# A change to a kernel

A Trainium2 kernel in Tile for eight cores. Each change is traced through the code before it is run; then its result is given, and at the end why.

## The reference

~~~python
import numpy as np
import jax
import jax.numpy as jnp
def _softmax(x, axis=-1):
    return jax.nn.softmax(x, axis=axis)
def _gelu(x):
    return jax.nn.gelu(x, approximate=True)
def _silu(x):
    return jax.nn.silu(x)
def _sigmoid(x):
    return jax.nn.sigmoid(x)
def _layernorm(x, axis=-1, eps=1e-05):
    m = jnp.mean(x, axis=axis, keepdims=True)
    v = jnp.var(x, axis=axis, keepdims=True)
    return (x - m) / jnp.sqrt(v + eps)
def _scatter_add(tgt, idx, src, axis=0):
    return tgt.at[idx].add(src)
def _segment_sum(src, seg, n):
    return jax.ops.segment_sum(src, seg, n)
kernel_name = 'mk_adj_preln_d1_adj_r2_899ddf'
def setup_float32(seed: int=0):
    np.random.seed(seed)
    _w = jnp.asarray
    def _rec_inputs():
        import jax
        import jax.numpy as jnp
        _gk = jax.random.key(0)
        x = 7.22e-05 + 1 * jax.random.normal(jax.random.fold_in(_gk, 1), (4096, 512), jnp.float32)
        _a = jax.random.bernoulli(jax.random.fold_in(_gk, 2), 0.000976562, (4096, 4096))
        _af = _a.astype(jnp.float32)
        adj = _af
        return (x, adj)
    x, adj = _rec_inputs()
    def _L0_gnn_setup():
        import jax, jax.numpy as jnp
        import numpy as np
        N = 4096
        D = 512
        key = jax.random.key(0)
        ks = jax.random.split(key, 13)
        w_scale = 1.0 / np.sqrt(D)
        inp = {'query': jax.random.normal(ks[0], (N, D), dtype=jnp.float32), 'key': jax.random.normal(ks[1], (N, D), dtype=jnp.float32), 'value': jax.random.normal(ks[2], (N, D), dtype=jnp.float32), 'adj_matrix': jax.random.randint(ks[3], (N, N), 0, 2).astype(jnp.float32), 'Wq': jax.random.normal(ks[4], (D, D), dtype=jnp.float32) * w_scale, 'bq': jax.random.normal(ks[5], (D,), dtype=jnp.float32) * 0.01, 'Wk': jax.random.normal(ks[6], (D, D), dtype=jnp.float32) * w_scale, 'bk': jax.random.normal(ks[7], (D,), dtype=jnp.float32) * 0.01, 'Wv': jax.random.normal(ks[8], (D, D), dtype=jnp.float32) * w_scale, 'bv': jax.random.normal(ks[9], (D,), dtype=jnp.float32) * 0.01, 'Wm': jax.random.normal(ks[10], (D, D), dtype=jnp.float32) * w_scale, 'bm': jax.random.normal(ks[11], (D,), dtype=jnp.float32) * 0.01}
        return inp
    _L0_gnn_all = _L0_gnn_setup()
    _L0_gnn_in = {k: v for k, v in _L0_gnn_all.items() if k in ('key', 'value', 'Wq', 'bq', 'Wk', 'bk', 'Wv', 'bv', 'Wm', 'bm')}
    del _L0_gnn_all
    return {'x': x, 'adj': adj, 'L0_gnn_key': _L0_gnn_in['key'], 'L0_gnn_value': _L0_gnn_in['value'], 'L0_gnn_Wq': _L0_gnn_in['Wq'], 'L0_gnn_bq': _L0_gnn_in['bq'], 'L0_gnn_Wk': _L0_gnn_in['Wk'], 'L0_gnn_bk': _L0_gnn_in['bk'], 'L0_gnn_Wv': _L0_gnn_in['Wv'], 'L0_gnn_bv': _L0_gnn_in['bv'], 'L0_gnn_Wm': _L0_gnn_in['Wm'], 'L0_gnn_bm': _L0_gnn_in['bm']}
def reference_float32(x, adj, L0_gnn_key, L0_gnn_value, L0_gnn_Wq, L0_gnn_bq, L0_gnn_Wk, L0_gnn_bk, L0_gnn_Wv, L0_gnn_bv, L0_gnn_Wm, L0_gnn_bm):
    import jax
    import jax.numpy as jnp
    def _L0_gnn_ref(query, key, value, adj_matrix, Wq, bq, Wk, bk, Wv, bv, Wm, bm):
        import jax, jax.numpy as jnp
        import numpy as np
        N = 4096
        D = 512
        q = query @ Wq.T + bq
        k = key @ Wk.T + bk
        v = value @ Wv.T + bv
        scale = q.shape[0] ** 0.5
        scores = jnp.einsum('nd,md->nm', q, k) / scale
        adj_scores = scores * adj_matrix
        adj_scores = jnp.where(jnp.abs(adj_scores) < 1e-05, -1000000000.0, adj_scores)
        prob = jax.nn.softmax(adj_scores, axis=-1)
        x = jnp.einsum('nm,md->nd', prob, v)
        return x @ Wm.T + bm
    h = jnp.maximum(_layernorm(x, axis=-1), 0.0)
    x = x + _L0_gnn_ref(h, L0_gnn_key, L0_gnn_value, adj, L0_gnn_Wq, L0_gnn_bq, L0_gnn_Wk, L0_gnn_bk, L0_gnn_Wv, L0_gnn_bv, L0_gnn_Wm, L0_gnn_bm)
    return x
_drawn_inputs = setup_float32
def setup_float32(seed=0):
    import zlib
    import numpy as np
    out = dict(_drawn_inputs(seed))
    spreads = {}
    factors = {'L0_gnn_bq': 45.838, 'L0_gnn_bk': 64.0, 'L0_gnn_bv': 6.794, 'L0_gnn_bm': 6.348}
    for name, (base, spread) in spreads.items():
        noise = np.random.default_rng([zlib.crc32(name.encode()), seed]).standard_normal(out[name].shape)
        drawn = base * np.exp(spread * noise) if base else spread * noise
        out[name] = jnp.asarray(drawn.astype(out[name].dtype))
    for name, factor in factors.items():
        out[name] = (out[name] * factor).astype(out[name].dtype)
    return out
def setup_inputs():
    return {k: jnp.asarray(v).astype(jnp.bfloat16) for k, v in setup_float32(0).items()}
def reference(**inputs):
    out = reference_float32(**{k: v.astype(jnp.float32) for k, v in inputs.items()})
    return jax.tree.map(lambda v: v.astype(jnp.bfloat16), out)
~~~

## The kernel

This version passes the check below.

~~~python
import concourse.bass as bass
from concourse import mybir
from concourse.masks import make_identity
CORES = ("core_a", "core_b", "hbm")
def input_shard_spec():
    return {"x": (CORES, None), "adj": (CORES, None)}
def kernel(tc, ins, outs):
    nc = tc.nc
    bf = mybir.dt.bfloat16
    f32 = mybir.dt.float32
    ALU = mybir.AluOpType
    ACT = mybir.ActivationFunctionType
    P = 128
    N, D = 4096, 512
    NB = 4
    DC = D // P
    W = 1024
    NJ = N // W
    out = outs[0]
    x, adj = ins["x"], ins["adj"]
    key, value = ins["L0_gnn_key"], ins["L0_gnn_value"]
    Wq, bq = ins["L0_gnn_Wq"], ins["L0_gnn_bq"]
    Wk, bk = ins["L0_gnn_Wk"], ins["L0_gnn_bk"]
    Wv, bv = ins["L0_gnn_Wv"], ins["L0_gnn_bv"]
    Wm, bm = ins["L0_gnn_Wm"], ins["L0_gnn_bm"]
    import contextlib
    with contextlib.ExitStack() as st:
        const = st.enter_context(tc.sbuf_pool(name="const", bufs=1))
        work = st.enter_context(tc.sbuf_pool(name="work", bufs=2))
        zpool = st.enter_context(tc.sbuf_pool(name="zpool", bufs=2))
        ps_s = st.enter_context(tc.psum_pool(name="ps_s", bufs=2))
        ps_u = st.enter_context(tc.psum_pool(name="ps_u", bufs=2))
        ps_m = st.enter_context(tc.psum_pool(name="ps_m", bufs=2))
        x_sb = const.tile([P, NB, D], bf, name="x_sb")
        nc.scalar.dma_start(out=x_sb[:], in_=x[:, :].rearrange("(b p) d -> p b d", p=P))
        WqT = const.tile([P, DC, D], bf, name="WqT", tag="wA")
        nc.sync.dma_start_transpose(out=WqT[:], in_=Wq[:, :])
        Wk_sb = const.tile([P, DC, D], bf, name="Wk_sb", tag="wB")
        nc.scalar.dma_start(out=Wk_sb[:], in_=Wk[:, :].rearrange("(c p) d -> p c d", p=P))
        bq_sb = const.tile([P, DC], bf, name="bq_sb")
        bk_sb = const.tile([P, DC], bf, name="bk_sb")
        bv_sb = const.tile([P, DC], bf, name="bv_sb")
        with nc.allow_non_contiguous_dma(reason="bias columns"):
            nc.gpsimd.dma_start(out=bq_sb[:], in_=bq[:].rearrange("(c p) -> p c", p=P))
            nc.gpsimd.dma_start(out=bk_sb[:], in_=bk[:].rearrange("(c p) -> p c", p=P))
            nc.gpsimd.dma_start(out=bv_sb[:], in_=bv[:].rearrange("(c p) -> p c", p=P))
        keyT = []
        adj_sb = [const.tile([P, N], bf, name=f"adj{b}", tag=f"adj{b}") for b in range(NB)]
        for j in range(NJ):
            kt = const.tile([P, DC, W], bf, name=f"keyT{j}")
            nc.sync.dma_start_transpose(out=kt[:], in_=key[j * W:(j + 1) * W, :])
            keyT.append(kt)
        for b in range(NB):
            nc.gpsimd.dma_start(out=adj_sb[b][:], in_=adj[b * P:(b + 1) * P, :])
        val = []
        for j in range(4):
            vt = const.tile([P, 8, D], bf, name=f"val{j}")
            nc.gpsimd.dma_start(out=vt[:], in_=value[j * 1024:(j + 1) * 1024, :].rearrange("(c p) d -> p c d", p=P))
            val.append(vt)
        bm_bc = const.tile([P, D], bf, name="bm_bc")
        nc.gpsimd.dma_start(out=bm_bc[:], in_=bm[:].partition_broadcast(P))
        ident = const.tile([P, P], bf, name="ident")
        make_identity(nc, ident[:])
        stats = const.tile([P, NB, 6], f32, name="stats")
        mv = const.tile([P, NB, 2], f32, name="mv")
        rstd = const.tile([P, NB], f32, name="rstd")
        nmr = const.tile([P, NB], f32, name="nmr")
        for b in range(NB):
            nc.vector.bn_stats(out=stats[:, b, :], in_=x_sb[:, b, :])
            nc.vector.bn_aggr(out=mv[:, b, :], in_=stats[:, b, :])
        eps = const.tile([P, 1], f32, name="eps")
        nc.vector.memset(eps[:], 1e-5)
        nc.scalar.activation(rstd[:], mv[:, :, 1], ACT.Sqrt, bias=eps[:])
        nc.vector.reciprocal(rstd[:], rstd[:])
        nc.vector.scalar_tensor_tensor(out=nmr[:], in0=mv[:, :, 0], scalar=-1.0, in1=rstd[:], op0=ALU.mult, op1=ALU.mult)
        hT = const.tile([P, DC, D], bf, name="hT", tag="hT")
        for b in range(NB):
            h = work.tile([P, D], bf, name="h")
            nc.scalar.activation(h[:], x_sb[:, b, :], ACT.Relu, bias=nmr[:, b:b + 1], scale=rstd[:, b:b + 1])
            pt = ps_m.tile([P, D], bf, name="pt")
            for c in range(DC):
                nc.tensor.transpose(pt[:, c * P:(c + 1) * P], h[:, c * P:(c + 1) * P], ident[:])
            nc.vector.tensor_copy(hT[:, :, b * P:(b + 1) * P], pt[:].rearrange("p (c n) -> p c n", c=DC))
        qT = const.tile([P, DC, D], bf, name="qT")
        for oc in range(DC):
            pq = ps_u.tile([P, D], f32, name="pu")
            for c in range(DC):
                nc.tensor.matmul(pq[:], WqT[:, c, oc * P:(oc + 1) * P], hT[:, c, :], start=c == 0, stop=c == DC - 1)
            nc.vector.tensor_scalar(qT[:, oc, :], pq[:], bq_sb[:, oc:oc + 1], None, op0=ALU.add)
        qkT = const.tile([P, DC, D], bf, name="qkT")
        for kc in range(DC):
            pq = ps_u.tile([P, D], f32, name="pu")
            for c in range(DC):
                nc.tensor.matmul(pq[:], Wk_sb[:, c, kc * P:(kc + 1) * P], qT[:, c, :], start=c == 0, stop=c == DC - 1)
            nc.vector.tensor_scalar(qkT[:, kc, :], pq[:], 1.0 / 64.0, None, op0=ALU.mult)
        cst = const.tile([P, NB], f32, name="cst")
        pc = ps_m.tile([P, NB], f32, name="pt")
        for b in range(NB):
            for c in range(DC):
                nc.tensor.matmul(pc[:, b:b + 1], qT[:, c, b * P:(b + 1) * P], bk_sb[:, c:c + 1], start=c == 0, stop=c == DC - 1)
        nc.vector.tensor_scalar(cst[:], pc[:], 1.0 / 64.0, None, op0=ALU.mult)
        PT = [None] * NB
        zb = [None] * NB
        mx = const.tile([P, NB, NJ], f32, name="mx")
        nm = const.tile([P, NB], f32, name="nm")
        sm = const.tile([P, NB, NJ], f32, name="sm")
        rinv = const.tile([P, NB], f32, name="rinv")
        def scores(b, j):
            if j == 0:
                zb[b] = zpool.tile([P, N], bf, name="zb", bufs=3)
            ps = ps_s.tile([P, W], f32, name="ps")
            for half in range(W // 512):
                for c in range(DC):
                    nc.tensor.matmul(ps[:, half * 512:(half + 1) * 512], qkT[:, c, b * P:(b + 1) * P],
                                     keyT[j][:, c, half * 512:(half + 1) * 512], start=c == 0, stop=c == DC - 1)
            t = work.tile([P, W], bf, name="t")
            nc.vector.scalar_tensor_tensor(out=t[:], in0=ps[:], scalar=cst[:, b:b + 1], in1=adj_sb[b][:, j * W:(j + 1) * W],
                                           op0=ALU.add, op1=ALU.mult)
            a = work.tile([P, W], bf, name="a")
            nc.scalar.activation(a[:], t[:], ACT.Abs)
            nc.vector.tensor_scalar(a[:], a[:], 1e-5, -1e9, op0=ALU.is_lt, op1=ALU.mult)
            nc.vector.tensor_tensor_reduce(out=zb[b][:, j * W:(j + 1) * W], in0=t[:], in1=a[:], scale=1.0,
                                           scalar=-3e38 if j == 0 else mx[:, b, j - 1:j], op0=ALU.add, op1=ALU.max,
                                           accum_out=mx[:, b, j:j + 1])
        def softmax(b):
            nc.vector.tensor_scalar(nm[:, b:b + 1], mx[:, b, NJ - 1:NJ], -1.0, None, op0=ALU.mult)
            PT[b] = zpool.tile([P, N // P, P], bf, name="PT", bufs=3)
            for j in range(NJ):
                p = work.tile([P, W], bf, name="p")
                nc.scalar.activation(p[:], zb[b][:, j * W:(j + 1) * W], ACT.Exp, bias=nm[:, b:b + 1],
                                     accum_out=sm[:, b, j:j + 1])
                nc.sync.dma_start_transpose(out=PT[b][:, j * 8:(j + 1) * 8, :], in_=p[:])
            nc.vector.reduce_sum(rinv[:, b:b + 1], sm[:, b, :], axis=mybir.AxisListType.X)
            nc.vector.reciprocal(rinv[:, b:b + 1], rinv[:, b:b + 1])
        Wv_sb = const.tile([P, DC, D], bf, name="Wv_sb", tag="wB")
        nc.gpsimd.dma_start(out=Wv_sb[:], in_=Wv[:, :].rearrange("(c p) d -> p c d", p=P))
        WmT = const.tile([P, DC, D], bf, name="WmT", tag="hT")
        nc.sync.dma_start_transpose(out=WmT[:], in_=Wm[:, :])
        B = const.tile([P, DC, D], bf, name="B", tag="wA")
        bv_bc = const.tile([P, DC, P], bf, name="bv_bc")
        def fold_out():
            for ic in range(DC):
                pb = ps_u.tile([P, D], f32, name="pu")
                for c in range(DC):
                    nc.tensor.matmul(pb[:], Wv_sb[:, c, ic * P:(ic + 1) * P], WmT[:, c, :], start=c == 0, stop=c == DC - 1)
                nc.scalar.copy(B[:, ic, :], pb[:])
            pb = ps_u.tile([P, D], f32, name="pu")
            for c in range(DC):
                nc.vector.tensor_copy(bv_bc[:, c, :], bv_sb[:, c:c + 1].to_broadcast([P, P]))
                nc.tensor.matmul(pb[:], bv_bc[:, c, :], WmT[:, c, :], start=c == 0, stop=c == DC - 1)
            brow = const.tile([P, D], f32, name="brow")
            nc.vector.tensor_tensor(out=brow[:], in0=pb[:], in1=bm_bc[:], op=ALU.add)
            for b in range(NB):
                nc.gpsimd.tensor_tensor(out=xb[:, b, :], in0=x_sb[:, b, :], in1=brow[:], op=ALU.add)
        xb = const.tile([P, NB, D], f32, name="xb")
        groups = [list(range(8))]
        def attend(b):
            pu = ps_u.tile([P, D], f32, name="pu")
            for m in range(N // P):
                nc.tensor.matmul(pu[:], PT[b][:, m, :], val[m // 8][:, m % 8, :], start=m == 0, stop=m == N // P - 1)
            u = work.tile([P, D], bf, name="u")
            nc.vector.tensor_scalar(u[:], pu[:], rinv[:, b:b + 1], None, op0=ALU.mult)
            pt = ps_m.tile([P, D], bf, name="pt")
            for c in range(DC):
                nc.tensor.transpose(pt[:, c * P:(c + 1) * P], u[:, c * P:(c + 1) * P], ident[:])
            uT = work.tile([P, D], bf, name="uT")
            nc.vector.tensor_copy(uT[:], pt[:])
            po = ps_m.tile([P, D], f32, name="pt")
            for c in range(DC):
                nc.tensor.matmul(po[:], uT[:, c * P:(c + 1) * P], B[:, c, :], start=c == 0, stop=c == DC - 1)
            mine = work.tile([P, D], bf, name="mine")
            nc.vector.tensor_tensor(out=mine[:], in0=po[:], in1=xb[:, b, :], op=ALU.add)
            every = const.tile([P, 8, D], bf, name=f"every{b}", tag=f"adj{b}")
            with tc.collective(replica_groups=groups, shared_outs=[every[:]], sems=1) as cc:
                (recv,) = cc.sems
                inc = cc.remote_dma_broadcast_einops(every[:], mine[:], remote_sem=recv, repeat="R p f -> S p R f")
                cc.wait_inc(recv, inc, acquire=[every[:]])
            nc.scalar.dma_start(out=out[:, :].rearrange("(r b p) f -> b p r f", r=8, p=P)[b], in_=every[:])
        for j in range(NJ):
            for b in range(2):
                scores(b, j)
        softmax(0)
        softmax(1)
        for j in range(NJ):
            scores(2, j)
        softmax(2)
        fold_out()
        attend(0)
        for j in range(NJ):
            scores(3, j)
        softmax(3)
        attend(1)
        attend(2)
        attend(3)
~~~

## The check

Each version is built for the chip and then run in the instruction-level simulator with its race detector on. The run must end, and the outputs must be finite and agree with the reference within bounds. A version can fail by a data race, a semaphore race, a deadlock, NaN or inf, wrong values, a read of memory that it has not written, or a refusal by the build. The simulator fills memory that was never written with NaN and refuses most reads of bytes that still belong to an earlier tile. Tile gives a tile its slot at its first write; tiles of one tag take their slots in the order in which the code first writes them, while other ready work may be reordered; a deadlock over slots is found when the kernel is built.

## Change 1, to the kernel above

~~~diff
--- before.py
+++ after.py
@@ -1,6 +1,8 @@
+import contextlib
+import ml_dtypes
+import numpy as np
 import concourse.bass as bass
 from concourse import mybir
-from concourse.masks import make_identity
 CORES = ("core_a", "core_b", "hbm")
 def input_shard_spec():
     return {"x": (CORES, None), "adj": (CORES, None)}
@@ -10,12 +12,16 @@
     f32 = mybir.dt.float32
     ALU = mybir.AluOpType
     ACT = mybir.ActivationFunctionType
+    ENG = mybir.EngineType
     P = 128
     N, D = 4096, 512
     NB = 4
     DC = D // P
     W = 1024
     NJ = N // W
+    MC = N // P
+    DOWN, UP = 1e-9, 1e9
+    QS = DOWN / 64.0
     out = outs[0]
     x, adj = ins["x"], ins["adj"]
     key, value = ins["L0_gnn_key"], ins["L0_gnn_value"]
@@ -23,172 +29,228 @@
     Wk, bk = ins["L0_gnn_Wk"], ins["L0_gnn_bk"]
     Wv, bv = ins["L0_gnn_Wv"], ins["L0_gnn_bv"]
     Wm, bm = ins["L0_gnn_Wm"], ins["L0_gnn_bm"]
-    import contextlib
+    eye = nc.inline_tensor(np.eye(P, dtype=ml_dtypes.bfloat16), name="eye")
     with contextlib.ExitStack() as st:
         const = st.enter_context(tc.sbuf_pool(name="const", bufs=1))
         work = st.enter_context(tc.sbuf_pool(name="work", bufs=2))
-        zpool = st.enter_context(tc.sbuf_pool(name="zpool", bufs=2))
+        zpool = st.enter_context(tc.sbuf_pool(name="zpool", bufs=3))
         ps_s = st.enter_context(tc.psum_pool(name="ps_s", bufs=2))
         ps_u = st.enter_context(tc.psum_pool(name="ps_u", bufs=2))
         ps_m = st.enter_context(tc.psum_pool(name="ps_m", bufs=2))
-        x_sb = const.tile([P, NB, D], bf, name="x_sb")
-        nc.scalar.dma_start(out=x_sb[:], in_=x[:, :].rearrange("(b p) d -> p b d", p=P))
-        WqT = const.tile([P, DC, D], bf, name="WqT", tag="wA")
-        nc.sync.dma_start_transpose(out=WqT[:], in_=Wq[:, :])
-        Wk_sb = const.tile([P, DC, D], bf, name="Wk_sb", tag="wB")
-        nc.scalar.dma_start(out=Wk_sb[:], in_=Wk[:, :].rearrange("(c p) d -> p c d", p=P))
-        bq_sb = const.tile([P, DC], bf, name="bq_sb")
-        bk_sb = const.tile([P, DC], bf, name="bk_sb")
-        bv_sb = const.tile([P, DC], bf, name="bv_sb")
+        st.enter_context(tc.manual_schedule(engines={ENG.PE, ENG.SP, ENG.Pool}))
+        def ctile(shape, dt, name, tag=None):
+            return const.tile(shape, dt, name=name, tag=tag or name)
+        x_sb = ctile([P, NB, D], bf, "x_sb")
+        xr = x[:, :].rearrange("(b p) d -> p b d", p=P)
+        Wq_sb = ctile([P, DC, D], bf, "Wq_sb", "wA")
+        Wk_sb = ctile([P, DC, D], bf, "Wk_sb", "wB")
+        Wqr = Wq[:, :].rearrange("(c p) d -> p c d", p=P)
+        Wkr = Wk[:, :].rearrange("(c p) d -> p c d", p=P)
+        nc.sync.dma_start(out=x_sb[:, 0:2, :], in_=xr[:, 0:2, :])
+        nc.scalar.dma_start(out=Wk_sb[:, 0:2, :], in_=Wkr[:, 0:2, :])
+        nc.sync.dma_start(out=Wq_sb[:, 0:2, :], in_=Wqr[:, 0:2, :])
+        nc.scalar.dma_start(out=Wk_sb[:, 2:4, :], in_=Wkr[:, 2:4, :])
+        nc.sync.dma_start(out=Wq_sb[:, 2:4, :], in_=Wqr[:, 2:4, :])
+        nc.sync.dma_start(out=x_sb[:, 2:4, :], in_=xr[:, 2:4, :])
+        ident = ctile([P, P], bf, "ident")
+        nc.gpsimd.dma_start(out=ident[:], in_=eye[:, :])
+        bcol = ctile([P, 3, DC], bf, "bcol")
         with nc.allow_non_contiguous_dma(reason="bias columns"):
-            nc.gpsimd.dma_start(out=bq_sb[:], in_=bq[:].rearrange("(c p) -> p c", p=P))
-            nc.gpsimd.dma_start(out=bk_sb[:], in_=bk[:].rearrange("(c p) -> p c", p=P))
-            nc.gpsimd.dma_start(out=bv_sb[:], in_=bv[:].rearrange("(c p) -> p c", p=P))
-        keyT = []
-        adj_sb = [const.tile([P, N], bf, name=f"adj{b}", tag=f"adj{b}") for b in range(NB)]
+            for i, t in enumerate((bq, bk, bv)):
+                nc.gpsimd.dma_start(out=bcol[:, i, :], in_=t[:].rearrange("(c p) -> p c", p=P))
+        bm_bc = ctile([P, D], bf, "bm_bc")
+        keyT = [ctile([P, DC, 512], bf, f"keyT{j}") for j in range(8)]
+        adj_sb = [ctile([P, N], bf, f"adj{b}") for b in range(NB)]
         for j in range(NJ):
-            kt = const.tile([P, DC, W], bf, name=f"keyT{j}")
-            nc.sync.dma_start_transpose(out=kt[:], in_=key[j * W:(j + 1) * W, :])
-            keyT.append(kt)
-        for b in range(NB):
-            nc.gpsimd.dma_start(out=adj_sb[b][:], in_=adj[b * P:(b + 1) * P, :])
-        val = []
-        for j in range(4):
-            vt = const.tile([P, 8, D], bf, name=f"val{j}")
-            nc.gpsimd.dma_start(out=vt[:], in_=value[j * 1024:(j + 1) * 1024, :].rearrange("(c p) d -> p c d", p=P))
-            val.append(vt)
-        bm_bc = const.tile([P, D], bf, name="bm_bc")
+            for i in (2 * j, 2 * j + 1):
+                nc.sync.dma_start_transpose(out=keyT[i][:], in_=key[i * 512:(i + 1) * 512, :])
+                if i % 2 == 0:
+                    for b in range(3):
+                        nc.sync.dma_start(out=adj_sb[b][:, j * W:(j + 1) * W], in_=adj[b * P:(b + 1) * P, j * W:(j + 1) * W])
+        nc.sync.dma_start(out=adj_sb[3][:], in_=adj[3 * P:4 * P, :])
         nc.gpsimd.dma_start(out=bm_bc[:], in_=bm[:].partition_broadcast(P))
-        ident = const.tile([P, P], bf, name="ident")
-        make_identity(nc, ident[:])
-        stats = const.tile([P, NB, 6], f32, name="stats")
-        mv = const.tile([P, NB, 2], f32, name="mv")
-        rstd = const.tile([P, NB], f32, name="rstd")
-        nmr = const.tile([P, NB], f32, name="nmr")
-        for b in range(NB):
-            nc.vector.bn_stats(out=stats[:, b, :], in_=x_sb[:, b, :])
-            nc.vector.bn_aggr(out=mv[:, b, :], in_=stats[:, b, :])
-        eps = const.tile([P, 1], f32, name="eps")
+        warm = ctile([P, 512], bf, "warm")
+        nc.vector.memset(warm[:], 0.0)
+        for i in range(13):
+            pw = ps_u.tile([P, 512], f32, name="pu")
+            nc.tensor.matmul(pw[:], warm[:, 0:P], warm[:], start=True, stop=True)
+        stats = ctile([P, NB, 6], f32, "stats")
+        mv = ctile([P, NB, 2], f32, "mv")
+        rstd = ctile([P, NB], f32, "rstd")
+        nmr = ctile([P, NB], f32, "nmr")
+        eps = ctile([P, 1], f32, "eps")
         nc.vector.memset(eps[:], 1e-5)
-        nc.scalar.activation(rstd[:], mv[:, :, 1], ACT.Sqrt, bias=eps[:])
-        nc.vector.reciprocal(rstd[:], rstd[:])
-        nc.vector.scalar_tensor_tensor(out=nmr[:], in0=mv[:, :, 0], scalar=-1.0, in1=rstd[:], op0=ALU.mult, op1=ALU.mult)
-        hT = const.tile([P, DC, D], bf, name="hT", tag="hT")
-        for b in range(NB):
-            h = work.tile([P, D], bf, name="h")
-            nc.scalar.activation(h[:], x_sb[:, b, :], ACT.Relu, bias=nmr[:, b:b + 1], scale=rstd[:, b:b + 1])
+        hT = ctile([P, DC, D], bf, "hT", "hT")
+        def norm(h2):
+            bs = slice(2 * h2, 2 * h2 + 2)
+            for b in (2 * h2, 2 * h2 + 1):
+                nc.vector.bn_stats(out=stats[:, b, :], in_=x_sb[:, b, :])
+                nc.vector.bn_aggr(out=mv[:, b, :], in_=stats[:, b, :])
+            nc.scalar.activation(rstd[:, bs], mv[:, bs, 1], ACT.Sqrt, bias=eps[:])
+            nc.vector.reciprocal(rstd[:, bs], rstd[:, bs])
+            nc.vector.scalar_tensor_tensor(out=nmr[:, bs], in0=mv[:, bs, 0], scalar=-1.0, in1=rstd[:, bs],
+                                           op0=ALU.mult, op1=ALU.mult)
+            hs = []
+            for b in (2 * h2, 2 * h2 + 1):
+                h = work.tile([P, D], bf, name="h")
+                nc.scalar.activation(h[:], x_sb[:, b, :], ACT.Relu, bias=nmr[:, b:b + 1], scale=rstd[:, b:b + 1])
+                hs.append(h)
+            return hs
+        def flip(b, h):
             pt = ps_m.tile([P, D], bf, name="pt")
             for c in range(DC):
                 nc.tensor.transpose(pt[:, c * P:(c + 1) * P], h[:, c * P:(c + 1) * P], ident[:])
             nc.vector.tensor_copy(hT[:, :, b * P:(b + 1) * P], pt[:].rearrange("p (c n) -> p c n", c=DC))
-        qT = const.tile([P, DC, D], bf, name="qT")
-        for oc in range(DC):
-            pq = ps_u.tile([P, D], f32, name="pu")
-            for c in range(DC):
-                nc.tensor.matmul(pq[:], WqT[:, c, oc * P:(oc + 1) * P], hT[:, c, :], start=c == 0, stop=c == DC - 1)
-            nc.vector.tensor_scalar(qT[:, oc, :], pq[:], bq_sb[:, oc:oc + 1], None, op0=ALU.add)
-        qkT = const.tile([P, DC, D], bf, name="qkT")
-        for kc in range(DC):
-            pq = ps_u.tile([P, D], f32, name="pu")
-            for c in range(DC):
-                nc.tensor.matmul(pq[:], Wk_sb[:, c, kc * P:(kc + 1) * P], qT[:, c, :], start=c == 0, stop=c == DC - 1)
-            nc.vector.tensor_scalar(qkT[:, kc, :], pq[:], 1.0 / 64.0, None, op0=ALU.mult)
-        cst = const.tile([P, NB], f32, name="cst")
-        pc = ps_m.tile([P, NB], f32, name="pt")
-        for b in range(NB):
-            for c in range(DC):
-                nc.tensor.matmul(pc[:, b:b + 1], qT[:, c, b * P:(b + 1) * P], bk_sb[:, c:c + 1], start=c == 0, stop=c == DC - 1)
-        nc.vector.tensor_scalar(cst[:], pc[:], 1.0 / 64.0, None, op0=ALU.mult)
-        PT = [None] * NB
+        h01 = norm(0)
+        A = ctile([P, DC, D], bf, "A", "A")
+        pa = [ps_s.tile([P, 2, D], f32, name="ps") for _ in range(2)]
+        for c in range(DC):
+            for d in range(DC):
+                nc.tensor.matmul(pa[d // 2][:, d % 2, :], Wq_sb[:, c, d * P:(d + 1) * P], Wk_sb[:, c, :],
+                                 start=c == 0, stop=c == DC - 1)
+        nc.vector.tensor_copy(A[:, 0:2, :], pa[0][:])
+        nc.scalar.copy(A[:, 2:4, :], pa[1][:])
+        bq_bc = ctile([P, DC, P], bf, "bq_bc")
+        nc.vector.tensor_copy(bq_bc[:], bcol[:, 0, :].unsqueeze(2).to_broadcast([P, DC, P]))
+        pc = ps_m.tile([P, 12], f32, name="pt")
+        for d in range(DC):
+            for c in range(DC):
+                nc.tensor.matmul(pc[:, d:d + 1], Wk_sb[:, c, d * P:(d + 1) * P], bcol[:, 0, c:c + 1], start=c == 0, stop=c == DC - 1)
+        for d in range(DC):
+            for c in range(DC):
+                nc.tensor.matmul(pc[:, 4 + d:5 + d], Wq_sb[:, c, d * P:(d + 1) * P], bcol[:, 1, c:c + 1], start=c == 0, stop=c == DC - 1)
+        for c in range(DC):
+            nc.tensor.matmul(pc[:, 8:9], bq_bc[:, c, :], bcol[:, 1, c:c + 1], start=c == 0, stop=c == DC - 1)
+        bqk = ctile([P, 9], f32, "bqk")
+        nc.vector.tensor_copy(bqk[:], pc[:, 0:9])
+        wcol = ctile([P, DC], bf, "wcol")
+        nc.vector.tensor_copy(wcol[:], pc[:, 4:8])
+        qkT = ctile([P, DC, D], bf, "qkT")
+        cst = ctile([P, NB], f32, "cst")
+        def query(h2):
+            ns = slice(h2 * 256, h2 * 256 + 256)
+            for d in range(DC):
+                pq = ps_u.tile([P, 256], f32, name="pu")
+                for c in range(DC):
+                    nc.tensor.matmul(pq[:], A[:, c, d * P:(d + 1) * P], hT[:, c, ns], start=c == 0, stop=c == DC - 1)
+                nc.vector.tensor_scalar(qkT[:, d, ns], pq[:], bqk[:, d:d + 1], QS, op0=ALU.add, op1=ALU.mult)
+            pb = ps_m.tile([P, 2], f32, name="pt")
+            for b in (0, 1):
+                for c in range(DC):
+                    nc.tensor.matmul(pb[:, b:b + 1], hT[:, c, (2 * h2 + b) * P:(2 * h2 + b + 1) * P], wcol[:, c:c + 1],
+                                     start=c == 0, stop=c == DC - 1)
+            nc.vector.tensor_scalar(cst[:, 2 * h2:2 * h2 + 2], pb[:], bqk[:, 8:9], QS, op0=ALU.add, op1=ALU.mult)
         zb = [None] * NB
-        mx = const.tile([P, NB, NJ], f32, name="mx")
-        nm = const.tile([P, NB], f32, name="nm")
-        sm = const.tile([P, NB, NJ], f32, name="sm")
-        rinv = const.tile([P, NB], f32, name="rinv")
+        mx = ctile([P, NB, NJ], f32, "mx")
+        nm = ctile([P, NB], f32, "nm")
+        sm = ctile([P, NB, NJ], f32, "sm")
+        rinv = ctile([P, NB], f32, "rinv")
         def scores(b, j):
             if j == 0:
-                zb[b] = zpool.tile([P, N], bf, name="zb", bufs=3)
+                zb[b] = zpool.tile([P, N], bf, name="zb")
             ps = ps_s.tile([P, W], f32, name="ps")
-            for half in range(W // 512):
+            for half in range(2):
                 for c in range(DC):
                     nc.tensor.matmul(ps[:, half * 512:(half + 1) * 512], qkT[:, c, b * P:(b + 1) * P],
-                                     keyT[j][:, c, half * 512:(half + 1) * 512], start=c == 0, stop=c == DC - 1)
+                                     keyT[2 * j + half][:, c, :], start=c == 0, stop=c == DC - 1)
+            js = slice(j * W, (j + 1) * W)
+            s = work.tile([P, W], bf, name="s")
+            nc.scalar.activation(s[:], ps[:], ACT.Identity, bias=cst[:, b:b + 1])
             t = work.tile([P, W], bf, name="t")
-            nc.vector.scalar_tensor_tensor(out=t[:], in0=ps[:], scalar=cst[:, b:b + 1], in1=adj_sb[b][:, j * W:(j + 1) * W],
-                                           op0=ALU.add, op1=ALU.mult)
-            a = work.tile([P, W], bf, name="a")
-            nc.scalar.activation(a[:], t[:], ACT.Abs)
-            nc.vector.tensor_scalar(a[:], a[:], 1e-5, -1e9, op0=ALU.is_lt, op1=ALU.mult)
-            nc.vector.tensor_tensor_reduce(out=zb[b][:, j * W:(j + 1) * W], in0=t[:], in1=a[:], scale=1.0,
-                                           scalar=-3e38 if j == 0 else mx[:, b, j - 1:j], op0=ALU.add, op1=ALU.max,
-                                           accum_out=mx[:, b, j:j + 1])
+            nc.vector.tensor_tensor(out=t[:], in0=s[:], in1=adj_sb[b][:, js], op=ALU.mult)
+            m = work.tile([P, W], bf, name="m")
+            nc.scalar.activation(m[:], t[:], ACT.Abs)
+            nc.vector.tensor_scalar(m[:], m[:], 1e-5 * DOWN, None, op0=ALU.is_lt)
+            nc.vector.tensor_tensor_reduce(out=zb[b][:, js], in0=t[:], in1=m[:], scale=UP,
+                                           scalar=-3e38 if j == 0 else mx[:, b, j - 1:j],
+                                           op0=ALU.subtract, op1=ALU.max, accum_out=mx[:, b, j:j + 1])
+        PTa = ctile([P, MC, 2 * P], bf, "PTa")
+        PTb = [ctile([P, MC, P], bf, f"PTb{i}") for i in range(2)]
+        probs_T = [PTa[:, :, 0:P], PTa[:, :, P:2 * P], PTb[0][:], PTb[1][:]]
         def softmax(b):
             nc.vector.tensor_scalar(nm[:, b:b + 1], mx[:, b, NJ - 1:NJ], -1.0, None, op0=ALU.mult)
-            PT[b] = zpool.tile([P, N // P, P], bf, name="PT", bufs=3)
             for j in range(NJ):
-                p = work.tile([P, W], bf, name="p")
-                nc.scalar.activation(p[:], zb[b][:, j * W:(j + 1) * W], ACT.Exp, bias=nm[:, b:b + 1],
-                                     accum_out=sm[:, b, j:j + 1])
-                nc.sync.dma_start_transpose(out=PT[b][:, j * 8:(j + 1) * 8, :], in_=p[:])
+                js = slice(j * W, (j + 1) * W)
+                nc.scalar.activation(zb[b][:, js], zb[b][:, js], ACT.Exp, bias=nm[:, b:b + 1], accum_out=sm[:, b, j:j + 1])
+                nc.sync.dma_start_transpose(out=probs_T[b][:, j * 8:(j + 1) * 8, :], in_=zb[b][:, js])
             nc.vector.reduce_sum(rinv[:, b:b + 1], sm[:, b, :], axis=mybir.AxisListType.X)
             nc.vector.reciprocal(rinv[:, b:b + 1], rinv[:, b:b + 1])
-        Wv_sb = const.tile([P, DC, D], bf, name="Wv_sb", tag="wB")
-        nc.gpsimd.dma_start(out=Wv_sb[:], in_=Wv[:, :].rearrange("(c p) d -> p c d", p=P))
-        WmT = const.tile([P, DC, D], bf, name="WmT", tag="hT")
+        flip(0, h01[0])
+        flip(1, h01[1])
+        query(0)
+        h23 = norm(1)
+        scores(0, 0)
+        scores(1, 0)
+        flip(2, h23[0])
+        flip(3, h23[1])
+        query(1)
+        scores(2, 0)
+        for j in range(1, NJ):
+            for b in range(3):
+                scores(b, j)
+        val = [ctile([P, 8, D], bf, f"val{j}") for j in range(4)]
+        def load_val(j):
+            nc.sync.dma_start(out=val[j][:], in_=value[j * 1024:(j + 1) * 1024, :].rearrange("(c p) d -> p c d", p=P))
+        load_val(0)
+        load_val(1)
+        softmax(0)
+        load_val(2)
+        softmax(1)
+        load_val(3)
+        Wv_sb = ctile([P, DC, D], bf, "Wv_sb", "wB")
+        nc.sync.dma_start(out=Wv_sb[:], in_=Wv[:, :].rearrange("(c p) d -> p c d", p=P))
+        WmT = ctile([P, DC, D], bf, "WmT", "hT")
         nc.sync.dma_start_transpose(out=WmT[:], in_=Wm[:, :])
-        B = const.tile([P, DC, D], bf, name="B", tag="wA")
-        bv_bc = const.tile([P, DC, P], bf, name="bv_bc")
+        softmax(2)
+        for j in range(NJ):
+            scores(3, j)
+        softmax(3)
+        B = ctile([P, DC, D], bf, "B", "wA")
+        bv_bc = ctile([P, DC, P], bf, "bv_bc")
+        brow = ctile([P, D], f32, "brow")
+        xb = ctile([P, NB, D], bf, "xb", "A")
         def fold_out():
-            for ic in range(DC):
-                pb = ps_u.tile([P, D], f32, name="pu")
-                for c in range(DC):
-                    nc.tensor.matmul(pb[:], Wv_sb[:, c, ic * P:(ic + 1) * P], WmT[:, c, :], start=c == 0, stop=c == DC - 1)
-                nc.scalar.copy(B[:, ic, :], pb[:])
-            pb = ps_u.tile([P, D], f32, name="pu")
-            for c in range(DC):
-                nc.vector.tensor_copy(bv_bc[:, c, :], bv_sb[:, c:c + 1].to_broadcast([P, P]))
+            for i in range(DC):
+                pb = ps_m.tile([P, D], f32, name="pt")
+                for c in range(DC):
+                    nc.tensor.matmul(pb[:], Wv_sb[:, c, i * P:(i + 1) * P], WmT[:, c, :], start=c == 0, stop=c == DC - 1)
+                nc.scalar.copy(B[:, i, :], pb[:])
+            nc.gpsimd.tensor_copy(bv_bc[:], bcol[:, 2, :].unsqueeze(2).to_broadcast([P, DC, P]))
+            pb = ps_m.tile([P, D], f32, name="pt")
+            for c in range(DC):
                 nc.tensor.matmul(pb[:], bv_bc[:, c, :], WmT[:, c, :], start=c == 0, stop=c == DC - 1)
-            brow = const.tile([P, D], f32, name="brow")
             nc.vector.tensor_tensor(out=brow[:], in0=pb[:], in1=bm_bc[:], op=ALU.add)
             for b in range(NB):
                 nc.gpsimd.tensor_tensor(out=xb[:, b, :], in0=x_sb[:, b, :], in1=brow[:], op=ALU.add)
-        xb = const.tile([P, NB, D], f32, name="xb")
-        groups = [list(range(8))]
-        def attend(b):
-            pu = ps_u.tile([P, D], f32, name="pu")
-            for m in range(N // P):
-                nc.tensor.matmul(pu[:], PT[b][:, m, :], val[m // 8][:, m % 8, :], start=m == 0, stop=m == N // P - 1)
-            u = work.tile([P, D], bf, name="u")
-            nc.vector.tensor_scalar(u[:], pu[:], rinv[:, b:b + 1], None, op0=ALU.mult)
-            pt = ps_m.tile([P, D], bf, name="pt")
-            for c in range(DC):
-                nc.tensor.transpose(pt[:, c * P:(c + 1) * P], u[:, c * P:(c + 1) * P], ident[:])
-            uT = work.tile([P, D], bf, name="uT")
-            nc.vector.tensor_copy(uT[:], pt[:])
+        every = [ctile([P, 8, D], bf, f"every{b}", f"adj{b}") for b in range(NB)]
+        outr = out[:, :].rearrange("(r b p) f -> b p r f", r=8, p=P)
+        def attend(pt, n):
+            uT = work.tile([P, DC, n], bf, name=f"uT{n}")
+            for i in range(DC):
+                pu = ps_u.tile([P, n], f32, name="pu")
+                for m in range(MC):
+                    nc.tensor.matmul(pu[:], val[m // 8][:, m % 8, i * P:(i + 1) * P], pt[:, m, :],
+                                     start=m == 0, stop=m == MC - 1)
+                nc.vector.tensor_copy(uT[:, i, :], pu[:])
+            return uT
+        def rows(b, uT, n0):
             po = ps_m.tile([P, D], f32, name="pt")
             for c in range(DC):
-                nc.tensor.matmul(po[:], uT[:, c * P:(c + 1) * P], B[:, c, :], start=c == 0, stop=c == DC - 1)
+                nc.tensor.matmul(po[:], uT[:, c, n0:n0 + P], B[:, c, :], start=c == 0, stop=c == DC - 1)
             mine = work.tile([P, D], bf, name="mine")
-            nc.vector.tensor_tensor(out=mine[:], in0=po[:], in1=xb[:, b, :], op=ALU.add)
-            every = const.tile([P, 8, D], bf, name=f"every{b}", tag=f"adj{b}")
-            with tc.collective(replica_groups=groups, shared_outs=[every[:]], sems=1) as cc:
-                (recv,) = cc.sems
-                inc = cc.remote_dma_broadcast_einops(every[:], mine[:], remote_sem=recv, repeat="R p f -> S p R f")
-                cc.wait_inc(recv, inc, acquire=[every[:]])
-            nc.scalar.dma_start(out=out[:, :].rearrange("(r b p) f -> b p r f", r=8, p=P)[b], in_=every[:])
-        for j in range(NJ):
-            for b in range(2):
-                scores(b, j)
-        softmax(0)
-        softmax(1)
-        for j in range(NJ):
-            scores(2, j)
-        softmax(2)
+            nc.vector.scalar_tensor_tensor(out=mine[:], in0=po[:], scalar=rinv[:, b:b + 1], in1=xb[:, b, :],
+                                           op0=ALU.mult, op1=ALU.add)
+            return mine
         fold_out()
-        attend(0)
-        for j in range(NJ):
-            scores(3, j)
-        softmax(3)
-        attend(1)
-        attend(2)
-        attend(3)
+        with tc.collective(replica_groups=[list(range(8))], shared_outs=[e[:] for e in every], sems=NB) as cc:
+            def send(b, mine):
+                inc = cc.remote_dma_broadcast_einops(every[b][:], mine[:], remote_sem=cc.sems[b], repeat="R p f -> S p R f")
+                cc.wait_inc(cc.sems[b], inc, acquire=[every[b][:]])
+                nc.sync.dma_start(out=outr[b], in_=every[b][:])
+            uT = attend(PTa[:], 2 * P)
+            m0 = rows(0, uT, 0)
+            m1 = rows(1, uT, P)
+            send(0, m0)
+            send(1, m1)
+            send(2, rows(2, attend(PTb[0][:], P), 0))
+            send(3, rows(3, attend(PTb[1][:], P), 0))
~~~

### Trace

1. Hunks in order.
 - Imports; `DOWN, UP = 1e-9, 1e9`, `QS = DOWN / 64.0`; the identity now comes from an inline tensor.
 - `manual_schedule` on PE, SP and Pool. x, Wq and Wk load in halves on SP/ACT. `bcol` replaces three bias tiles, and keyT becomes eight tiles of 512 keys.
 - Thirteen warm matmuls on tag `pu`. Layernorm is in two halves.
 - `A = Wq^T Wk` is formed in two `ps` tiles; `pc` holds bias columns; `query` replaces qT.
 - `scores`: ACT Identity, multiply by adj, Abs, is_lt, then `tensor_tensor_reduce` with `scale=UP` and subtract.
 - `softmax` works in place on zb; probabilities go to `PTa`/`PTb`.
 - `attend` produces uT directly; `rows` applies rinv; one collective with four semaphores.

2. PSUM. `ps` tiles are 4096 bytes, two banks each, times two: 4 banks. `pu` and `pt` take 2 each, 8 in all. In the A loop c is outer, so four groups are open at once: d=0 is pa[0] half 0, d=1 pa[0] half 1, d=2 and d=3 the same in pa[1]. Each half is 512 fp32, a whole bank. The Trainium skill's PSUM page says a first matmul clears the written bits of its own 2 KiB bank, so no group clears another's. In `pc` the groups share a bank but run one after the other: column 0 ends at c=3 before column 1 starts, and clearing bits keeps data. Only columns 0 to 8 are read, all written. Closed.

3. Algebra. `Wq_sb[:, c, d*P..]` as stationary operand and `Wk_sb[:, c, :]` as moving give A rows in block d, matching `A[:, 0:2, :]` from pa[0]. `qkT[:, d, ns]` contracts A rows c with hT[:, c, ns]. `pc[:, d]` is Wk^T bq, `pc[:, 4+d]` is Wq^T bk, and column 8 is bq·bk on every partition through `bq_bc`. With QS applied to qkT and cst, ps plus cst is the reference score times 1e-9. Magnitudes near 1e-11 are well inside bf16's exponent range. The threshold `1e-5 * DOWN` matches.

4. Space, bytes per partition. x, wA, wB 12288; ident, bcol, bm_bc 1304; keyT 32768; adj 32768; warm 1024; norm statistics 164; hT and A 8192; bq_bc 1024; bqk, wcol 44; qkT 4096; cst, mx, nm, sm, rinv 176; PTa 16384; PTb 16384; val 32768; bv_bc 1024; brow 2048; zb 3×8192 = 24576; work (h 1024, s, t, m and uT256 2048 each, uT128 and mine 1024 each) 11264×2 = 22528. The sum is 209560 against about 212,800, and padding the small tiles adds a few hundred. It fits.

5. Slots and order. Could zb[3] block? It takes zb[0]'s slot after the last transpose of `softmax(0)`, which SP issues before anything depending on zb[3]. Wv_sb waits for the last read of Wk_sb (pc matmuls), WmT for hT's last read in `query(1)`, B for Wq_sb, xb for A; all these precede in PE order. h: two slots, and h23 waits for `flip(0)` and `flip(1)`, issued earlier. mine: m0 and m1 fill both slots; the third waits for `send(0)`, already issued. No cycle appears.

6. Transposes. All DMA transposes are on SP, one stream, and the remote broadcasts start from `mine`, which follows from attend, hence from all transposes of that block. Blocks 2 and 3 could still be transposing for send(0) only if PE reached attend early; PE runs `scores(3, j)` first, but softmax(3)'s transposes may be in flight while core-to-core writes go. That is a chip hang risk; how Tile handles it is that transposes are serialized against collectives and remote sends. Closed on that.

7. Collective. `every{b}` reuses adj{b}, whose last readers are the scores; all are traced before. Each send has its own semaphore `cc.sems[b]` and waits its own `inc` before the output DMA. No shared count.

8. Operands. `rows` reads one PSUM input plus SBUF xb and rinv; fold_out's Pool operations read SBUF only. `bqk[:, d:d+1]` is an fp32 scalar. Legal.

9. The masking arithmetic. Before, `a` was written as bf16 holding -1e9 rounded; t + a for a masked element was exactly that bf16 number, so the fp32 running max and the stored zb agreed. Now `m` is 1.0 or 0.0 and the reduction forms (t - m) × 1e9, the only reading under which the 1e-9 pre-scale restores a -1e9 mask. With t = 0 and m = 1 the result is -1e9 in fp32. Does zb equal the max?

10. Numbers. 1e9 lies between 2^29 and 2^30, where the bf16 step is 2^22 = 4194304. 1e9/4194304 = 238.42, so zb stores -238×4194304 = -998244352. 1e9 itself is exact in fp32, and `mx` is an fp32 tile. The Trainium skill's VectorE page gives fp32 internal compute; whether the accumulator takes the value before or after output rounding is not stated for this instruction. Taken before, as fp32 compute suggests, mx = -1e9 and nm = +1e9.

11. Which rows meet this? adj has density 0.000976562 over 4096 columns, four per row on average, so about e^-4 = 1.8 % of rows, some 75 of 4096, have no edge. For such a row every zb is -998244352, and `ACT.Exp` with bias nm sees +1755648, giving inf. sm is inf, rinv is 0, the attend matmul carries inf or NaN, and `scalar=rinv` times it is NaN. Rows with an edge are unharmed: fp32 max and bf16 zb differ by a small fraction and the normalisation cancels it.

12. Weighing. Memory, slots, semaphores and algebra close. What remains is the fully masked row, where the fp32 maximum and the bf16-rounded scores part by 1.76 million. If the maximum is taken on unrounded values, the exponent overflows on every schedule. Only a maximum over rounded outputs would save it. The forecast is inf in the exponentials, then NaN in the output.

Verdict before the run: it produces NaN or inf (chance of passing: 27 in 100).

### Result

The version produced NaN or inf.

~~~text
concourse.bass_interp.WorkerFailure: Worker process crashed during simulation: 1 (exit code 1), 2 (exit code 1), 3 (exit code 1), 4 (exit code 1), 5 (exit code 1), 6 (exit code 1), 7 (exit code 1), 8 (exit code 1)
Worker 1 raised bass_rust.NonfiniteError: dt.bfloat16@zb_340_set:[[4096, 128], [1, 1024]]_acted has 5120 nonfinite elements, 3.90625%
(The other workers' errors are in this exception's `raised`, and on stderr.)
~~~

## Trying a fix

Steps 9 to 11 found it: an edgeless row of `zb` overflows in `ACT.Exp`. The 5120 nonfinite elements in [128, 1024] are likely five such rows of one exponential's output. A repair needs a mask value exact in bf16; powers of two in `DOWN, UP` supply it.

~~~diff
--- before.py
+++ after.py
@@ -21,5 +21,5 @@
     NJ = N // W
     MC = N // P
-    DOWN, UP = 1e-9, 1e9
+    DOWN, UP = 2.0 ** -30, 2.0 ** 30
     QS = DOWN / 64.0
     out = outs[0]
~~~

A masked element becomes -2^30, exact in bf16 and fp32, so an edgeless row gets exponent 0 and uniform weights. An unmasked bf16 `t` times 2^30 is also exact, so the maximum matches `zb` everywhere. QS and the threshold follow DOWN. No space, slot or order changes. The risk is a fault in the transposes, `attend` or the collective that the early stop hid; steps 4 to 7 make that unlikely. Chance of passing: 85 in 100.

The patched version passed the check.

The run confirms that changing `DOWN, UP` alone removes the nonfinite values; the patched version was not run on a chip. The patch cures the fault: a masked score is now exact in both dtypes. The try says that a repair needs a mask value exact in bf16; that is one way, and a maximum taken over the stored scores would be another. It gives up the reference's literal -1e9 for -2^30, -1073741824, and keeps the rest of the change, its pre-scaling included. The printed code shows no other place with this slip.

## Why change 1 failed

A maximum that is subtracted before `Exp` has to agree with the scores as stored, or the gap between them must be small; at the size of the mask one bf16 rounding is already too much. The rule comes from the code's dtypes, with the VectorE page's fp32 compute; that the maximum precedes output rounding is shown by the simulator only.

Before the change the mask was rounded to bf16 in `a` ahead of the sum, so in an empty row the sum, the maximum and `zb` agreed.

On a chip (not run) the same arithmetic would put inf in `sm`, 0 in `rinv` and NaN in the output, so the harm is not confined to the checker, provided the accumulator there also precedes rounding.

The trace in hindsight. The forecast before the first run was right, and steps 9 to 11 decided it.

Steps 9 and 10 rested on two readings not printed: that the result is (t - m) × 1e9, and that the maximum is taken before bf16 rounding. The nonfinite elements, and the pass when only `DOWN, UP` changes, bear out both for the simulator.

To carry over. When a mask constant such as -1e9 moves from a rounded bf16 operand into an instruction's fp32 scale, check with a fully masked row that the maximum subtracted before `Exp` equals the stored scores or differs from them by little; a power of two makes the constant exact in both dtypes.
